# A change to a kernel

A Trainium2 kernel in Tile for eight cores. Each change is traced through the code before it is run; then its result is given, and at the end why.

## The inputs

From the reference program:

~~~python
kernel_name = 'mk_vit_tower_d1_tok_img1024_r4_b172aa'
~~~

The reference program's inputs, by name, type and shape, before any split over the cores:

~~~text
x: bfloat16 [8, 256, 256, 1]
L0_tok_Wa: bfloat16 [1024, 1]
L0_tok_ba: bfloat16 [1]
L0_tok_Wd1: bfloat16 [3072, 3]
L0_tok_bd1: bfloat16 [3]
L0_tok_Wd2: bfloat16 [12288, 3]
L0_tok_bd2: bfloat16 [3]
L0_tok_Wd3: bfloat16 [49152, 3]
L0_tok_bd3: bfloat16 [3]
L0_attn_A: bfloat16 [64]
L0_attn_Wb: bfloat16 [256, 64]
L0_attn_bb: bfloat16 [64]
L0_attn_Wc: bfloat16 [64, 256]
L0_attn_bc: bfloat16 [256]
L0_attn_Wd: bfloat16 [256, 256]
L0_attn_bd: bfloat16 [256]
L0_attn_Wdelta: bfloat16 [256, 64]
L0_attn_bdelta: bfloat16 [64]
L0_ffn_clip_x: bfloat16 [1]
L0_ffn_clip_down: bfloat16 [1]
L0_ffn_w_gate: bfloat16 [704, 256]
L0_ffn_w_up: bfloat16 [704, 256]
L0_ffn_w_down: bfloat16 [256, 704]
~~~

## The kernel

This version passes the check below.

~~~python
import ml_dtypes
import numpy as np
import concourse.bass as bass
from concourse import mybir
BF = mybir.dt.bfloat16
F32 = mybir.dt.float32
I8 = mybir.dt.int8
F16 = mybir.dt.float16
F32R = mybir.dt.float32r
ALU = mybir.AluOpType
ACT = mybir.ActivationFunctionType
AX = mybir.AxisListType
ALLC = ("core_a", "core_b", "hbm")
GROUPS = [list(range(8))]
def input_shard_spec():
    return {
        "x": (ALLC, None, None, None),
        "L0_ffn_w_gate": (ALLC, None),
        "L0_ffn_w_up": (ALLC, None),
        "L0_ffn_w_down": (ALLC, None),
    }
def _consts():
    S = np.zeros((256, 128), np.float32)
    sc = np.zeros((256,), np.float32)
    low = np.zeros((256,), np.float32)
    for base, lvl, high in ((0, 1, 0), (64, 1, 1), (128, 2, 0), (160, 2, 1), (192, 3, 0), (224, 3, 1)):
        w = 1 << lvl
        for i in range(128 // w):
            S[base + i, i * w:(i + 1) * w] = 1.0
            if high:
                S[base + i, i * w + w // 2:(i + 1) * w] = -1.0
            sc[base + i] = 2.0 ** -lvl
            low[base + i] = 1 - high
    c1 = (S * sc[:, None]).T
    salh = np.zeros((128, 2, 256), np.float32)
    sb = np.zeros((128, 2, 128), np.float32)
    for l in range(2):
        s = S[l * 128:(l + 1) * 128]
        lo = low[l * 128:(l + 1) * 128][:, None]
        salh[:, l, :128] = s * lo
        salh[:, l, 128:] = s * (1 - lo)
        sb[:, l] = s
    mask = np.zeros((128, 208), np.float32)
    sel = np.zeros((128, 4, 9), np.float32)
    for p in range(128):
        q = p % 32
        mask[p, q * 3:q * 3 + 3] = 2
        if p < 64 or q < 16:
            mask[p, 96 + q * 3:96 + q * 3 + 3] = 4 if p < 64 else 8
        if 64 <= p < 80:
            mask[p, 192 + p - 64] = 8
        blk = p // 32
        if p >= 64:
            sel[p, 0, 1] = 1
        sel[p, 1, 0 if p < 64 else 2] = 1
        if blk in (1, 3):
            sel[p, 2, 4] = 1
        if blk == 2:
            sel[p, 2, 6] = 1
        sel[p, 3, 3 if blk in (0, 2) else 5] = 1
    bsel = np.zeros((128, 128), np.float32)
    bsel[0, :] = 1
    bsel[1, :64] = 1
    bsel[2, 64:] = 1
    c2 = np.concatenate([salh.reshape(128, 512), sb.reshape(128, 256), mask, np.eye(128, dtype=np.float32), sel.reshape(128, 36), bsel], axis=1)
    return c1.astype(ml_dtypes.bfloat16), c2.astype(np.float16)
def kernel(tc, ins, outs):
    nc = tc.nc
    out = outs[0]
    x = ins["x"]
    c1_np, c2_np = _consts()
    def I(n):
        h = ins[n]
        return h[tuple(slice(None) for _ in h.shape)]
    c1_d = nc.inline_tensor(c1_np, name="haar_fwd")
    c2_d = nc.inline_tensor(c2_np, name="haar_inv")
    id_d = nc.inline_tensor(np.eye(128, dtype=np.float32), name="ident_f32")
    V, A, P, T = nc.vector, nc.scalar, nc.gpsimd, nc.tensor
    with tc.sbuf_pool(name="sb", bufs=1) as sb, tc.psum_pool(name="ps", bufs=1) as ps, tc.manual_schedule():
        def st(shape, dt=F32, name=None):
            return sb.tile(shape, dt, name=name)
        def bank(k, dt=F32, shape=(128, 512), name=None):
            return ps.tile(list(shape), dt, tag=f"bank{k}", name=name or f"bank{k}")
        X = st([128, 2, 256], BF, "X")
        nc.sync.dma_start(out=X[:], in_=x[0, :, :, 0].rearrange("(r p) c -> p r c", p=128))
        ST = st([128, 256], BF, "ST")
        nc.sync.dma_start(out=ST[:], in_=c1_d[:, :])
        W1 = st([128, 2, 2, 2, 64, 3], BF, "W1")
        W23 = st([128, 768], BF, "W23")
        Wa = st([128, 2, 2, 16], BF, "Wa")
        nhalf = st([128, 1], F32, "nhalf")
        V.memset(nhalf[:], -0.5)
        V.memset(W1[0:64, :, 0], 0.0)
        P.memset(W23[:], 0.0)
        V.memset(Wa[:], 0.0)
        W2 = W23[0:64, :].rearrange("p (R h C n j) -> p R h C n j", R=2, h=2, C=2, j=3)
        W3 = W23[64:128, 0:384].rearrange("p (R h C n j) -> p R h C n j", R=2, h=2, C=2, j=3)
        d3 = I("L0_tok_Wd3").rearrange("(b R i C n) j -> b i R (C n j)", b=3, R=2, i=64, C=2)
        d2 = I("L0_tok_Wd2").rearrange("(b R i C n) j -> b i R (C n j)", b=3, R=2, i=32, C=2)
        d1 = I("L0_tok_Wd1").rearrange("(b R i C n) j -> b i R (C n j)", b=3, R=2, i=16, C=2)
        da = I("L0_tok_Wa").rearrange("(R i C n) o -> i R (C n o)", R=2, i=16, C=2)
        def wdst(w, r0, n, hf):
            return w[r0:r0 + n, :, hf].rearrange("p R C n j -> p R (C n j)")
        C2 = st([128, 512 + 256 + 208 + 128 + 36 + 128], F16, "C2")
        SaLH = C2[:, 0:512]
        Sb = C2[:, 512:768].rearrange("p (l n) -> p l n", l=2)
        maskC = C2[:, 768:976]
        identb = C2[:, 976:1104]
        selC = C2[:, 1104:1140].rearrange("p (k e) -> p k e", k=4)
        bsel = C2[:, 1140:1268]
        brow = st([128, 9], BF, "brow")
        V.memset(brow[:], 0.0)
        V.memset(brow[0:1, 8:9], -1e30)
        Wc = st([128, 256], F32R, "Wc")
        V.memset(Wc[64:128, :].bitcast(F32), 0.0)
        Wg = st([88, 2, 256], BF, "Wg")
        Wdn = st([32, 704], BF, "Wdn")
        clip = st([128, 2], BF, "clip")
        hv = st([64, 3], BF, "hv")
        identf = st([128, 128], F32, "identf")
        Wdb = st([128, 2, 128], F32R, "Wdb")
        Wd = st([128, 2, 256], F32R, "Wd")
        nc.sync.dma_start(out=wdst(W1, 64, 64, 0), in_=d3[0])
        nc.sync.dma_start(out=wdst(W1, 0, 64, 1), in_=d3[1])
        nc.sync.dma_start(out=wdst(W1, 64, 64, 1), in_=d3[2])
        nc.sync.dma_start(out=C2[:], in_=c2_d[:, :])
        nc.sync.dma_start(out=Wg[:, 0, :], in_=I("L0_ffn_w_gate"))
        nc.sync.dma_start(out=Wg[:, 1, :], in_=I("L0_ffn_w_up"))
        nc.sync.dma_start(out=Wdn[:], in_=I("L0_ffn_w_down"))
        nc.sync.dma_start(out=brow[0:1, 0:3], in_=I("L0_tok_bd3").unsqueeze(0))
        nc.sync.dma_start(out=brow[1:2, 3:6], in_=I("L0_tok_bd2").unsqueeze(0))
        nc.sync.dma_start(out=brow[2:3, 3:6], in_=I("L0_tok_bd1").unsqueeze(0))
        nc.sync.dma_start(out=brow[0:1, 6:7], in_=I("L0_tok_ba").unsqueeze(0))
        nc.sync.dma_start(out=clip[:, 0:1], in_=I("L0_ffn_clip_x").unsqueeze(0).to_broadcast([128, 1]))
        nc.sync.dma_start(out=clip[:, 1:2], in_=I("L0_ffn_clip_down").unsqueeze(0).to_broadcast([128, 1]))
        nc.sync.dma_start(out=hv[:, 2:3], in_=I("L0_attn_A").unsqueeze(1))
        nc.sync.dma_start(out=hv[:, 0:1], in_=I("L0_attn_bdelta").unsqueeze(1))
        nc.sync.dma_start(out=hv[:, 1:2], in_=I("L0_attn_bb").unsqueeze(1))
        nc.sync.dma_start(out=identf[:], in_=id_d[:, :])
        for (w, d, q) in ((W2, d2, 32), (W3, d1, 16)):
            P.dma_start(out=wdst(w, 32, q, 0), in_=d[0])
            P.dma_start(out=wdst(w, 0, q, 1), in_=d[1])
            P.dma_start(out=wdst(w, 32, q, 1), in_=d[2])
        P.dma_start(out=Wa[64:80].rearrange("p R C n -> p R (C n)"), in_=da)
        P.dma_start(out=Wdb[:, :, 0:64], in_=I("L0_attn_Wdelta").rearrange("(k p) h -> p k h", p=128))
        P.dma_start(out=Wdb[:, :, 64:128], in_=I("L0_attn_Wb").rearrange("(k p) h -> p k h", p=128))
        P.dma_start(out=Wd[:], in_=I("L0_attn_Wd").rearrange("(k p) d -> p k d", p=128))
        P.dma_start(out=Wc[0:64, :], in_=I("L0_attn_Wc"))
        P.dma_start(out=Wc[64:65, :], in_=I("L0_attn_bc").unsqueeze(0))
        P.dma_start(out=Wc[65:66, :], in_=I("L0_attn_bd").unsqueeze(0))
        ones = st([128, 128], F32, "ones")
        V.memset(ones[:], 1.0)
        half = st([128, 128], F32, "half")
        V.memset(half[:], 0.0)
        V.memset(half[0:64, 0:64], 1.0)
        V.memset(half[64:128, 64:128], 1.0)
        Z23 = st([128, 2, 2, 128], F16, "Z23")
        V.memset(Z23[:], 0.0)
        Z23r = st([128, 2, 2, 128], F32R, "Z23r")
        V.memset(Z23r[:].bitcast(F32), 0.0)
        warm = st([128, 1], F32, "warm")
        A.activation(warm[:], nhalf[:], ACT.Exp)
        STr = st([128, 256], F32R, "STr")
        V.tensor_copy(STr[:], ST[:])
        Y = st([128, 2, 2, 256], F32R, "Y")
        for C in range(2):
            yp = bank(C, name="yp")
            for R in range(2):
                T.matmul(yp[:, R * 256:(R + 1) * 256], lhsT=X[:, R, C * 128:(C + 1) * 128], rhs=ST[:], start=True, stop=True)
            if C == 0:
                A.copy(Y[:, C].rearrange("p r n -> p (r n)"), yp[:])
            else:
                V.tensor_copy(Y[:, C].rearrange("p r n -> p (r n)"), yp[:])
        Z1 = st([128, 2, 2, 128], F16, "Z1")
        Z1r = st([128, 2, 2, 128], F32R, "Z1r")
        zp1 = bank(2, name="zp1")
        zp2 = bank(3, name="zp2")
        for C in range(2):
            for R in range(2):
                b = R * 2 + C
                T.matmul(zp1[:, b * 128:(b + 1) * 128], lhsT=Y[:, C, R, 0:128], rhs=STr[:, 0:128], start=True, stop=True)
                T.matmul(zp2[:, b * 128:(b + 1) * 128], lhsT=Y[:, C, R, 128:256], rhs=STr[:, 128:256], start=True, stop=True)
        SaLHr = st([128, 512], F32R, "SaLHr")
        V.tensor_copy(SaLHr[:], SaLH)
        A.copy(Z1[:].rearrange("p r c n -> p (r c n)"), zp1[:])
        A.copy(Z1r[:].rearrange("p r c n -> p (r c n)"), zp1[:])
        zp2v = zp2[:].rearrange("p (r c n) -> p (r c) n", r=2, c=2)
        for z in (Z23, Z23r):
            zv = z[:].rearrange("p r c n -> p (r c) n")
            V.tensor_copy(zv[0:64, :, 0:64], zp2v[0:64, :, 0:64])
            V.tensor_copy(zv[64:128, :, 64:128], zp2v[64:128, :, 64:128])
        wmx = st([88, 2], F32, "wmx")
        V.tensor_reduce(out=wmx[:], in_=Wg[:], axis=AX.X, op=ALU.max, apply_absolute_value=True)
        dmx = st([32, 1], F32, "dmx")
        V.tensor_reduce(out=dmx[:], in_=Wdn[:], axis=AX.X, op=ALU.max, apply_absolute_value=True)
        winv = st([88, 2], F32, "winv")
        V.reciprocal(winv[:], wmx[:])
        dinv = st([32, 1], F32, "dinv")
        V.reciprocal(dinv[:], dmx[:])
        V.tensor_scalar(out=winv[:], in0=winv[:], scalar1=127.0, scalar2=None, op0=ALU.mult)
        V.tensor_scalar(out=dinv[:], in0=dinv[:], scalar1=127.0, scalar2=None, op0=ALU.mult)
        tm = st([128, 208], F32, "tm")
        V.memset(tm[:, 192:208], 0.0)
        tp = bank(4, name="tp")
        for g in range(4):
            gs = slice(32 * g, 32 * g + 32)
            for b in range(4):
                R, C = b // 2, b % 2
                n0 = 32 * (g % 2)
                T.matmul(tp[gs, 0:96], lhsT=Z1[:, R, C, gs], rhs=W1[:, R, g // 2, C, n0:n0 + 32, :].rearrange("p n j -> p (n j)"),
                         start=(b == 0), stop=(b == 3), tile_position=(0, 32 * g), skip_group_check=True)
        U1 = st([128, 4, 256], F32R, "U1")
        U23 = st([128, 4, 256], F32R, "U23")
        def inverse_rows(l, Z, U):
            for h in range(2):
                up = bank((1, 5, 6, 7)[l * 2 + h], name="up")
                for q in range(2):
                    b = 2 * h + q
                    T.matmul(up[:, q * 256:(q + 1) * 256], lhsT=Z[:, b // 2, b % 2, :], rhs=SaLHr[:, l * 256:(l + 1) * 256], start=True, stop=True)
                A.copy(U[:, 2 * h:2 * h + 2].rearrange("p b n -> p (b n)"), up[:])
        inverse_rows(0, Z1r, U1)
        for g in range(4):
            gs = slice(32 * g, 32 * g + 32)
            w = 96 if g < 2 else 48
            for b in range(4):
                R, C = b // 2, b % 2
                o = ((R * 2 + g % 2) * 2 + C) * w
                T.matmul(tp[gs, 96:192], lhsT=Z23[:, R, C, gs], rhs=W23[:, o:o + 96],
                         start=(b == 0), stop=(b == 3), tile_position=(0, 32 * g), skip_group_check=True)
        for b in range(4):
            R, C = b // 2, b % 2
            T.matmul(tp[64:96, 192:208], lhsT=Z23[:, R, C, 64:96], rhs=Wa[:, R, C, :],
                     start=(b == 0), stop=(b == 3), tile_position=(0, 64), skip_group_check=True)
        inverse_rows(1, Z23r, U23)
        V.tensor_tensor(out=tm[:, 0:192], in0=tp[:, 0:192], in1=maskC[:, 0:192], op=ALU.mult)
        V.tensor_tensor(out=tm[64:96, 192:208], in0=tp[64:96, 192:208], in1=maskC[64:96, 192:208], op=ALU.mult)
        rs = st([128, 7], F32, "rs")
        V.tensor_reduce(out=rs[:, 0:6].rearrange("p (l j) -> p l j", l=2), in_=tm[:, 0:192].rearrange("p (l n j) -> p l j n", l=2, j=3), axis=AX.X, op=ALU.add)
        V.tensor_reduce(out=rs[:, 6:7], in_=tm[:, 192:208], axis=AX.X, op=ALU.add)
        wq = st([88, 2, 256], I8, "wq")
        wdq = st([88, 2, 256], F16, "wdq")
        for g in range(2):
            P.tensor_scalar(out=wq[:, g], in0=Wg[:, g], scalar1=winv[:, g:g + 1], scalar2=None, op0=ALU.mult)
        for g in range(2):
            P.tensor_scalar(out=wdq[:, g], in0=wq[:, g], scalar1=wmx[:, g:g + 1], scalar2=None, op0=ALU.mult)
        dq = st([32, 704], I8, "dq")
        ddq = st([32, 704], F16, "ddq")
        lg = bank(0, name="lg")
        T.matmul(lg[:, 0:9], lhsT=bsel, rhs=brow[:], start=True, stop=False, skip_group_check=True)
        T.matmul(lg[:, 0:3], lhsT=ones[:], rhs=rs[:, 0:3], start=False, stop=False, skip_group_check=True)
        T.matmul(lg[:, 3:7], lhsT=half[:], rhs=rs[:, 3:7], start=False, stop=True, skip_group_check=True)
        cf = st([128, 2], F32, "cf")
        V.tensor_copy(cf[:], clip[:])
        hvf = st([64, 3], F32, "hvf")
        V.tensor_copy(hvf[:], hv[:])
        cge = st([128, 2], F32, "cge")
        V.tensor_scalar(out=cge[:], in0=cf[:], scalar1=0.0, scalar2=None, op0=ALU.is_ge)
        capt = st([64, 256], F32, "capt")
        V.memset(capt[:], 20.0)
        cpos = st([128, 2], F32, "cpos")
        A.activation(cpos[:], cf[:], ACT.Abs)
        ce = st([128, 2], F32, "ce")
        A.activation(ce[:], cpos[:], ACT.Exp, scale=-1.0)
        lgv = lg[:, 0:9].rearrange("p (g s) -> p g s", s=3)
        mx = st([128, 3], F32, "mx")
        V.tensor_reduce(out=mx[:], in_=lgv, axis=AX.X, op=ALU.max)
        dl = st([128, 3, 3], F32, "dl")
        V.tensor_tensor(out=dl[:], in0=lgv, in1=mx[:].unsqueeze(2).to_broadcast([128, 3, 3]), op=ALU.subtract)
        ex = st([128, 3, 3], F32, "ex")
        A.activation(ex[:], dl[:], ACT.Exp)
        apos = st([64, 1], F32, "apos")
        A.activation(apos[:], hvf[:, 2:3], ACT.Softplus)
        sm = st([128, 3], F32, "sm")
        V.tensor_reduce(out=sm[:], in_=ex[:], axis=AX.X, op=ALU.add)
        e4 = st([128, 4, 9], F32, "e4")
        V.tensor_tensor(out=e4[:], in0=ex[:].rearrange("p g s -> p (g s)").unsqueeze(1).to_broadcast([128, 4, 9]), in1=selC, op=ALU.mult)
        sr = st([128, 3], F32, "sr")
        V.reciprocal(sr[:], sm[:])
        w4 = st([128, 4, 9], F32, "w4")
        V.tensor_tensor(out=w4[:].rearrange("p k (g s) -> p k g s", s=3), in0=e4[:].rearrange("p k (g s) -> p k g s", s=3),
                        in1=sr[:].unsqueeze(1).unsqueeze(3).to_broadcast([128, 4, 3, 3]), op=ALU.mult)
        wt = st([128, 4], F32, "wt")
        V.tensor_reduce(out=wt[:], in_=w4[:], axis=AX.X, op=ALU.add)
        WS = []
        for k, l in ((0, 0), (1, 0), (3, 1), (2, 1)):
            w = st([128, 128], F32R, f"WS{k}")
            V.tensor_scalar(out=w[:], in0=Sb[:, l, :], scalar1=wt[:, k:k + 1], scalar2=None, op0=ALU.mult)
            WS.append(w)
        A.activation(dq[:], Wdn[:], ACT.Copy, scale=dinv[:])
        V.tensor_scalar(out=ddq[:], in0=dq[:], scalar1=dmx[:], scalar2=None, op0=ALU.mult)
        H = [bank(2, shape=(128, 256), name="H0"), bank(3, shape=(128, 256), name="H1")]
        for R in range(2):
            for i, (U, o) in enumerate(((U1, 0), (U1, 128), (U23, 128), (U23, 0))):
                for C in range(2):
                    T.matmul(H[R][:, C * 128:(C + 1) * 128], lhsT=U[:, R * 2 + C, o:o + 128], rhs=WS[i][:], start=(i == 0 and C == 0), stop=False, skip_group_check=True)
        wtp = bank(5, F16, (128, 1024), name="wtp")
        for g in range(2):
            for k in range(2):
                T.transpose(wtp[:, (g * 2 + k) * 88:(g * 2 + k + 1) * 88], wdq[:, g, k * 128:(k + 1) * 128], identb[0:88, 0:88])
        for k in range(6):
            n = 128 if k < 5 else 64
            T.transpose(wtp[0:n, 512 + k * 32:512 + (k + 1) * 32], ddq[:, k * 128:k * 128 + n], identb[0:32, 0:32])
        def layernorm(dst, tag):
            mv = st([128, 2, 2], F32, "mv" + tag)
            rstd = st([128, 2], F32, "rstd" + tag)
            ve = st([128, 2], F32, "ve" + tag)
            bs = st([128, 2, 6], F32, "bs" + tag)
            for R in range(2):
                V.bn_stats(bs[:, R], H[R][:])
            for R in range(2):
                V.bn_aggr(mv[:, R, :], bs[:, R])
            for R in range(2):
                V.tensor_scalar(out=ve[:, R:R + 1], in0=mv[:, R, 1:2], scalar1=1e-5, scalar2=None, op0=ALU.add)
                P.tensor_tensor(out=rstd[:, R:R + 1], in0=ve[:, R:R + 1], in1=nhalf[:], op=ALU.pow)
            for R in range(2):
                V.tensor_scalar(out=dst[:, R, :], in0=H[R][:], scalar1=mv[:, R, 0:1], scalar2=rstd[:, R:R + 1], op0=ALU.subtract, op1=ALU.mult)
        GU = st([128, 4, 768], F16, "GU")
        WDN = st([128, 6, 256], F16, "WDN")
        wgT = st([128, 4, 88], F16, "wgT")
        wdT = st([128, 6, 32], F16, "wdT")
        P.memset(wdT[64:128, 5, :], 0.0)
        P.memset(GU[:, :, 704:768], 0.0)
        cs = st([64, 257], F32, "cs")
        P.memset(cs[:, 0:1], 0.0)
        hT = st([128, 256], F32R, "hT")
        P.memset(hT[64:128, :].bitcast(F32), 1.0)
        xn = st([128, 2, 256], F32, "xn")
        layernorm(xn, "a")
        xnT = st([128, 2, 256], F32R, "xnT")
        for R in range(2):
            xp = bank((4, 6)[R], name="xp")
            for k in range(2):
                T.transpose(xp[:, k * 128:(k + 1) * 128], xn[:, R, k * 128:(k + 1) * 128], identf[:])
            A.copy(xnT[:, :, R * 128:(R + 1) * 128], xp[:, 0:256].rearrange("p (k t) -> p k t", k=2))
        V.tensor_copy(wgT[:].rearrange("p a i -> p (a i)"), wtp[:, 0:352])
        V.tensor_copy(wdT[:, 0:5, :].rearrange("p k d -> p (k d)"), wtp[:, 512:672])
        V.tensor_copy(wdT[0:64, 5, :], wtp[0:64, 672:704])
        with tc.collective(replica_groups=GROUPS, shared_outs=[GU[:], WDN[:]], sems=2) as cc:
            i1 = cc.remote_dma_broadcast_einops(GU[:, :, 0:704], wgT[:], remote_sem=cc.sems[0], repeat="R p a i -> S p a (R i)")
            i2 = cc.remote_dma_broadcast_einops(WDN[:], wdT[:], remote_sem=cc.sems[1], repeat="R p k d -> S p k (R d)")
            cc.wait_inc(cc.sems[0], i1, acquire=[GU[:]])
            cc.wait_inc(cc.sems[1], i2, acquire=[WDN[:]])
        anegs = st([64, 1], F32, "anegs")
        V.tensor_scalar(out=anegs[:], in0=apos[:], scalar1=-1.0, scalar2=None, op0=ALU.mult)
        cap = st([64, 1], F32, "cap")
        V.reciprocal(cap[:], apos[:])
        V.tensor_scalar(out=capt[:], in0=capt[:], scalar1=cap[:], scalar2=None, op0=ALU.mult)
        zd, zB = bank(0, shape=(64, 256), name="zd"), bank(1, shape=(64, 256), name="zB")
        for h, z in enumerate((zd, zB)):
            for k in range(2):
                T.matmul(z[:], lhsT=Wdb[:, k, h * 64:(h + 1) * 64], rhs=xnT[:, k, :], start=(k == 0), stop=(k == 1))
        for R in range(2):
            for k in range(2):
                T.matmul(H[R][:], lhsT=xnT[:, k, R * 128:(R + 1) * 128], rhs=Wd[:, k, :], start=False, stop=False, skip_group_check=True)
        dt_ = st([64, 256], F32, "delta")
        A.activation(dt_[:], zd[:], ACT.Softplus, bias=hvf[:, 0:1])
        A.activation(warm[0:64, :], dt_[:, 0:1], ACT.Exp)
        V.tensor_tensor_scan(out=cs[:, 1:257], data0=dt_[:], data1=capt[:], initial=0.0, op0=ALU.add, op1=ALU.min)
        df = st([64, 256], F32, "df")
        V.tensor_tensor(out=df[:], in0=cs[:, 1:257], in1=cs[:, 0:256], op=ALU.subtract)
        rr = st([64, 256], F32, "rr")
        A.activation(rr[:], df[:], ACT.Exp, scale=anegs[:])
        bbar = st([64, 256], F32, "bbar")
        V.scalar_tensor_tensor(out=bbar[:], in0=zB[:], scalar=hvf[:, 1:2], in1=dt_[:], op0=ALU.add, op1=ALU.mult)
        V.tensor_tensor_scan(out=hT[0:64, :], data0=bbar[:], data1=rr[:], initial=0.0, op0=ALU.add, op1=ALU.mult)
        for R in range(2):
            T.matmul(H[R][:], lhsT=hT[:, R * 128:(R + 1) * 128], rhs=Wc[:], start=False, stop=True, skip_group_check=True)
        cd = st([128, 2], F32, "cd")
        V.tensor_scalar(out=cd[:], in0=ce[:], scalar1=1.0, scalar2=None, op0=ALU.add)
        cn = st([128, 2], F32, "cn")
        V.tensor_tensor(out=cn[:], in0=ce[:], in1=cge[:], op=ALU.max)
        V.reciprocal(cd[:], cd[:])
        sig = st([128, 2], F32, "sig")
        V.scalar_tensor_tensor(out=sig[:], in0=cn[:], scalar=1.0 / 127.0, in1=cd[:], op0=ALU.mult, op1=ALU.mult)
        identS = st([128, 2, 128], F32, "identS")
        def global_scale(pm, j, tag, bk):
            tpm = bank(bk, name="tpm" + tag)
            T.matmul(tpm[:, 0:128], lhsT=pm[:].to_broadcast([128, 128]), rhs=identS[:, j], start=True, stop=True)
            g1 = st([128, 1], F32, "g1" + tag)
            V.tensor_reduce(out=g1[:], in_=tpm[:, 0:128], axis=AX.X, op=ALU.max)
            ev = st([128, 8], F32, "ev" + tag)
            with tc.collective(replica_groups=GROUPS, shared_outs=[ev[:]], sems=1) as cc:
                inc = cc.remote_dma_broadcast_einops(ev[:], g1[:], remote_sem=cc.sems[0], repeat="R p c -> S p (R c)")
                cc.wait_inc(cc.sems[0], inc, acquire=[ev[:]])
            s = st([128, 1], F32, "s" + tag)
            V.tensor_reduce(out=s[:], in_=ev[:], axis=AX.X, op=ALU.max)
            inv = st([128, 1], F32, "inv" + tag)
            V.reciprocal(inv[:], s[:])
            s127 = st([128, 1], F32, "s127" + tag)
            V.tensor_scalar(out=s127[:], in0=s[:], scalar1=1.0 / 127.0, scalar2=None, op0=ALU.mult)
            return s127, inv
        xm = st([128, 2, 256], F32, "xm")
        layernorm(xm, "b")
        h2 = st([128, 2, 256], F32, "h2")
        for R in range(2):
            A.copy(h2[:, R], H[R][:])
        A.activation(warm[:], h2[:, 0, 0:1], ACT.Silu)
        pm2 = st([128, 2], F32, "pm2")
        xt = bank(5, name="xt")
        for R in range(2):
            V.tensor_reduce(out=pm2[:, R:R + 1], in_=xm[:, R], axis=AX.X, op=ALU.max, apply_absolute_value=True)
            A.activation(identS[:, R], identf[:], ACT.Copy, scale=sig[:, R:R + 1])
            for k in range(2):
                T.transpose(xt[:, k * 256 + R * 128:k * 256 + (R + 1) * 128], xm[:, R, k * 128:(k + 1) * 128], identf[:])
        pmx = st([128, 1], F32, "pmx")
        V.tensor_reduce(out=pmx[:], in_=pm2[:], axis=AX.X, op=ALU.max)
        sx, ix = global_scale(pmx, 0, "x", 4)
        xq8 = st([128, 2, 256], I8, "xq8")
        xq = st([128, 2, 256], F16, "xq")
        V.tensor_scalar(out=xq8[:, 0], in0=xt[:, 0:256], scalar1=ix[:], scalar2=None, op0=ALU.mult)
        A.activation(xq8[:, 1], xt[:, 256:512], ACT.Copy, scale=ix[:])
        V.tensor_copy(xq[:, 0], xq8[:, 0])
        A.copy(xq[:, 1], xq8[:, 1])
        hh = st([128, 6, 256], F32, "hh")
        hm = st([128, 4], F32, "hm")
        chunks = ((0, 2, 0, 1), (2, 2, 6, 7), (4, 1, 2, 2), (5, 1, 3, 3))
        for c, (k0, nk, bg, bu) in enumerate(chunks):
            if bg == bu:
                bb = bank(bg, name=f"gu{c}")
                gp, upp = bb[:, 0:256], bb[:, 256:512]
            else:
                gp, upp = bank(bg, name=f"g{c}")[:], bank(bu, name=f"u{c}")[:]
            for k in range(2):
                for dst, a in ((gp, 0), (upp, 1)):
                    for t in range(nk):
                        kt = k0 + t
                        T.matmul(dst[:, t * 256:(t + 1) * 256], lhsT=GU[:, a * 2 + k, kt * 128:(kt + 1) * 128], rhs=xq[:, k, :], start=(k == 0 and t == 0 and (a == 0 or bg != bu)), stop=(k == 1), skip_group_check=True)
            sg = st([128, nk * 256], F32, f"sg{c}")
            A.activation(sg[:], gp, ACT.Silu, scale=sx[:])
            V.scalar_tensor_tensor(out=hh[:, k0:k0 + nk, :].rearrange("p t n -> p (t n)"), in0=upp, scalar=sx[:], in1=sg[:], op0=ALU.mult, op1=ALU.mult)
            if c:
                j0, jn = chunks[c - 1][:2]
                V.tensor_reduce(out=hm[:, c - 1:c], in_=hh[:, j0:j0 + jn, :].rearrange("p t n -> p (t n)"), axis=AX.X, op=ALU.max, apply_absolute_value=True)
        V.tensor_reduce(out=hm[:, 3:4], in_=hh[:, 5, :], axis=AX.X, op=ALU.max, apply_absolute_value=True)
        pmh = st([128, 1], F32, "pmh")
        V.tensor_reduce(out=pmh[:], in_=hm[:], axis=AX.X, op=ALU.max)
        sh, ih = global_scale(pmh, 1, "h", 4)
        hq8 = st([128, 6, 256], I8, "hq8")
        hqb = st([128, 6, 256], F16, "hqb")
        fo = [bank(R, shape=(128, 256), name=f"fo{R}") for R in range(2)]
        V.tensor_scalar(out=hq8[:, 0:2], in0=hh[:, 0:2], scalar1=ih[:], scalar2=None, op0=ALU.mult)
        A.activation(hq8[:, 2:4], hh[:, 2:4], ACT.Copy, scale=ih[:])
        V.tensor_scalar(out=hq8[:, 4:6], in0=hh[:, 4:6], scalar1=ih[:], scalar2=None, op0=ALU.mult)
        V.tensor_copy(hqb[:, 0:2], hq8[:, 0:2])
        A.copy(hqb[:, 2:4], hq8[:, 2:4])
        V.tensor_copy(hqb[:, 4:6], hq8[:, 4:6])
        ob = st([128, 2, 256], BF, "ob")
        for kt in (0, 1, 4, 5, 2, 3):
            for R in range(2):
                T.matmul(fo[R][:], lhsT=hqb[:, kt, R * 128:(R + 1) * 128], rhs=WDN[:, kt, :], start=(kt == 0), stop=(kt == 3))
        for R in range(2):
            V.scalar_tensor_tensor(out=ob[:, R], in0=fo[R][:], scalar=sh[:], in1=h2[:, R], op0=ALU.mult, op1=ALU.add)
        E = [st([128, 8, 256], BF, f"E{R}") for R in range(2)]
        with tc.collective(replica_groups=GROUPS, shared_outs=[E[0][:], E[1][:]], sems=2) as cc:
            inc = [cc.remote_dma_broadcast_einops(E[R][:], ob[:, R], remote_sem=cc.sems[R], repeat="R p c -> S p R c") for R in range(2)]
            for R in range(2):
                cc.wait_inc(cc.sems[R], inc[R], acquire=[E[R][:]])
        for R in range(2):
            for b in range(0, 8, 4):
                nc.sync.dma_start(out=out[b:b + 4, R * 128:(R + 1) * 128].rearrange("b p c -> p b c"), in_=E[R][:, b:b + 4, :])
~~~

## The check

Each version is built for the chip and then run in the instruction-level simulator with its race detector on. The run must end, and the outputs must be finite and agree with the reference within bounds. A version can fail by a data race, a semaphore race, a deadlock, NaN or inf, wrong values, a read of memory that it has not written, or a refusal by the build. The simulator fills memory that was never written with NaN and refuses most reads of bytes that still belong to an earlier tile. Tile gives a tile its slot at its first write; tiles of one tag take their slots in the order in which the code first writes them, while other ready work may be reordered; a deadlock over slots is found when the kernel is built.

## Change 1, to the kernel above

~~~diff
--- before.py
+++ after.py
@@ -81,6 +81,12 @@
             return sb.tile(shape, dt, name=name)
         def bank(k, dt=F32, shape=(128, 512), name=None):
             return ps.tile(list(shape), dt, tag=f"bank{k}", name=name or f"bank{k}")
+        zz = st([128, 512], BF, "zz")
+        V.memset(zz[:], 0.0)
+        junk = bank(7, name="junk")
+        def fill(n):
+            for _ in range(n):
+                T.matmul(junk[:], lhsT=zz[:, 0:128], rhs=zz[:], start=True, stop=True, skip_group_check=True)
         X = st([128, 2, 256], BF, "X")
         nc.sync.dma_start(out=X[:], in_=x[0, :, :, 0].rearrange("(r p) c -> p r c", p=128))
         ST = st([128, 256], BF, "ST")
@@ -162,6 +168,7 @@
         A.activation(warm[:], nhalf[:], ACT.Exp)
         STr = st([128, 256], F32R, "STr")
         V.tensor_copy(STr[:], ST[:])
+        fill(5)
         Y = st([128, 2, 2, 256], F32R, "Y")
         for C in range(2):
             yp = bank(C, name="yp")
@@ -171,6 +178,7 @@
                 A.copy(Y[:, C].rearrange("p r n -> p (r n)"), yp[:])
             else:
                 V.tensor_copy(Y[:, C].rearrange("p r n -> p (r n)"), yp[:])
+        fill(2)
         Z1 = st([128, 2, 2, 128], F16, "Z1")
         Z1r = st([128, 2, 2, 128], F32R, "Z1r")
         zp1 = bank(2, name="zp1")
@@ -189,16 +197,7 @@
             zv = z[:].rearrange("p r c n -> p (r c) n")
             V.tensor_copy(zv[0:64, :, 0:64], zp2v[0:64, :, 0:64])
             V.tensor_copy(zv[64:128, :, 64:128], zp2v[64:128, :, 64:128])
-        wmx = st([88, 2], F32, "wmx")
-        V.tensor_reduce(out=wmx[:], in_=Wg[:], axis=AX.X, op=ALU.max, apply_absolute_value=True)
-        dmx = st([32, 1], F32, "dmx")
-        V.tensor_reduce(out=dmx[:], in_=Wdn[:], axis=AX.X, op=ALU.max, apply_absolute_value=True)
-        winv = st([88, 2], F32, "winv")
-        V.reciprocal(winv[:], wmx[:])
-        dinv = st([32, 1], F32, "dinv")
-        V.reciprocal(dinv[:], dmx[:])
-        V.tensor_scalar(out=winv[:], in0=winv[:], scalar1=127.0, scalar2=None, op0=ALU.mult)
-        V.tensor_scalar(out=dinv[:], in0=dinv[:], scalar1=127.0, scalar2=None, op0=ALU.mult)
+        fill(2)
         tm = st([128, 208], F32, "tm")
         V.memset(tm[:, 192:208], 0.0)
         tp = bank(4, name="tp")
@@ -213,7 +212,7 @@
         U23 = st([128, 4, 256], F32R, "U23")
         def inverse_rows(l, Z, U):
             for h in range(2):
-                up = bank((1, 5, 6, 7)[l * 2 + h], name="up")
+                up = bank((1, 5, 6, 0)[l * 2 + h], name="up")
                 for q in range(2):
                     b = 2 * h + q
                     T.matmul(up[:, q * 256:(q + 1) * 256], lhsT=Z[:, b // 2, b % 2, :], rhs=SaLHr[:, l * 256:(l + 1) * 256], start=True, stop=True)
@@ -237,30 +236,31 @@
         rs = st([128, 7], F32, "rs")
         V.tensor_reduce(out=rs[:, 0:6].rearrange("p (l j) -> p l j", l=2), in_=tm[:, 0:192].rearrange("p (l n j) -> p l j n", l=2, j=3), axis=AX.X, op=ALU.add)
         V.tensor_reduce(out=rs[:, 6:7], in_=tm[:, 192:208], axis=AX.X, op=ALU.add)
-        wq = st([88, 2, 256], I8, "wq")
-        wdq = st([88, 2, 256], F16, "wdq")
-        for g in range(2):
-            P.tensor_scalar(out=wq[:, g], in0=Wg[:, g], scalar1=winv[:, g:g + 1], scalar2=None, op0=ALU.mult)
-        for g in range(2):
-            P.tensor_scalar(out=wdq[:, g], in0=wq[:, g], scalar1=wmx[:, g:g + 1], scalar2=None, op0=ALU.mult)
-        dq = st([32, 704], I8, "dq")
-        ddq = st([32, 704], F16, "ddq")
-        lg = bank(0, name="lg")
+        wmx = st([88, 2], F32, "wmx")
+        V.tensor_reduce(out=wmx[:], in_=Wg[:], axis=AX.X, op=ALU.max, apply_absolute_value=True)
+        winv = st([88, 2], F32, "winv")
+        V.reciprocal(winv[:], wmx[:])
+        lg = bank(5, name="lg")
         T.matmul(lg[:, 0:9], lhsT=bsel, rhs=brow[:], start=True, stop=False, skip_group_check=True)
         T.matmul(lg[:, 0:3], lhsT=ones[:], rhs=rs[:, 0:3], start=False, stop=False, skip_group_check=True)
         T.matmul(lg[:, 3:7], lhsT=half[:], rhs=rs[:, 3:7], start=False, stop=True, skip_group_check=True)
+        fill(6)
         cf = st([128, 2], F32, "cf")
         V.tensor_copy(cf[:], clip[:])
         hvf = st([64, 3], F32, "hvf")
         V.tensor_copy(hvf[:], hv[:])
         cge = st([128, 2], F32, "cge")
-        V.tensor_scalar(out=cge[:], in0=cf[:], scalar1=0.0, scalar2=None, op0=ALU.is_ge)
+        P.tensor_scalar(out=cge[:], in0=cf[:], scalar1=0.0, scalar2=None, op0=ALU.is_ge)
         capt = st([64, 256], F32, "capt")
-        V.memset(capt[:], 20.0)
+        P.memset(capt[:], 20.0)
         cpos = st([128, 2], F32, "cpos")
         A.activation(cpos[:], cf[:], ACT.Abs)
         ce = st([128, 2], F32, "ce")
         A.activation(ce[:], cpos[:], ACT.Exp, scale=-1.0)
+        cd = st([128, 2], F32, "cd")
+        P.tensor_scalar(out=cd[:], in0=ce[:], scalar1=1.0, scalar2=None, op0=ALU.add)
+        cn = st([128, 2], F32, "cn")
+        P.tensor_tensor(out=cn[:], in0=ce[:], in1=cge[:], op=ALU.max)
         lgv = lg[:, 0:9].rearrange("p (g s) -> p g s", s=3)
         mx = st([128, 3], F32, "mx")
         V.tensor_reduce(out=mx[:], in_=lgv, axis=AX.X, op=ALU.max)
@@ -286,13 +286,36 @@
             w = st([128, 128], F32R, f"WS{k}")
             V.tensor_scalar(out=w[:], in0=Sb[:, l, :], scalar1=wt[:, k:k + 1], scalar2=None, op0=ALU.mult)
             WS.append(w)
+        winv127 = st([88, 2], F32, "winv127")
+        V.tensor_scalar(out=winv127[:], in0=winv[:], scalar1=127.0, scalar2=None, op0=ALU.mult)
+        dmx = st([32, 1], F32, "dmx")
+        V.tensor_reduce(out=dmx[:], in_=Wdn[:], axis=AX.X, op=ALU.max, apply_absolute_value=True)
+        dinv = st([32, 1], F32, "dinv")
+        V.reciprocal(dinv[:], dmx[:])
+        V.tensor_scalar(out=dinv[:], in0=dinv[:], scalar1=127.0, scalar2=None, op0=ALU.mult)
+        wq = st([88, 2, 256], I8, "wq")
+        wdq = st([88, 2, 256], F16, "wdq")
+        for g in range(2):
+            P.tensor_scalar(out=wq[:, g], in0=Wg[:, g], scalar1=winv127[:, g:g + 1], scalar2=None, op0=ALU.mult)
+        for g in range(2):
+            P.tensor_scalar(out=wdq[:, g], in0=wq[:, g], scalar1=wmx[:, g:g + 1], scalar2=None, op0=ALU.mult)
+        dq = st([32, 704], I8, "dq")
+        ddq = st([32, 704], F16, "ddq")
+        crec = st([128, 2], F32, "crec")
+        V.reciprocal(crec[:], cd[:])
+        sig = st([128, 2], F32, "sig")
+        V.scalar_tensor_tensor(out=sig[:], in0=cn[:], scalar=1.0 / 127.0, in1=crec[:], op0=ALU.mult, op1=ALU.mult)
+        identS = st([128, 2, 128], F32, "identS")
         A.activation(dq[:], Wdn[:], ACT.Copy, scale=dinv[:])
+        for j in range(2):
+            A.activation(identS[:, j], identf[:], ACT.Copy, scale=sig[:, j:j + 1])
         V.tensor_scalar(out=ddq[:], in0=dq[:], scalar1=dmx[:], scalar2=None, op0=ALU.mult)
         H = [bank(2, shape=(128, 256), name="H0"), bank(3, shape=(128, 256), name="H1")]
         for R in range(2):
             for i, (U, o) in enumerate(((U1, 0), (U1, 128), (U23, 128), (U23, 0))):
                 for C in range(2):
                     T.matmul(H[R][:, C * 128:(C + 1) * 128], lhsT=U[:, R * 2 + C, o:o + 128], rhs=WS[i][:], start=(i == 0 and C == 0), stop=False, skip_group_check=True)
+        fill(4)
         wtp = bank(5, F16, (128, 1024), name="wtp")
         for g in range(2):
             for k in range(2):
@@ -340,6 +363,7 @@
             i2 = cc.remote_dma_broadcast_einops(WDN[:], wdT[:], remote_sem=cc.sems[1], repeat="R p k d -> S p k (R d)")
             cc.wait_inc(cc.sems[0], i1, acquire=[GU[:]])
             cc.wait_inc(cc.sems[1], i2, acquire=[WDN[:]])
+        fill(2)
         anegs = st([64, 1], F32, "anegs")
         V.tensor_scalar(out=anegs[:], in0=apos[:], scalar1=-1.0, scalar2=None, op0=ALU.mult)
         cap = st([64, 1], F32, "cap")
@@ -352,6 +376,7 @@
         for R in range(2):
             for k in range(2):
                 T.matmul(H[R][:], lhsT=xnT[:, k, R * 128:(R + 1) * 128], rhs=Wd[:, k, :], start=False, stop=False, skip_group_check=True)
+        fill(6)
         dt_ = st([64, 256], F32, "delta")
         A.activation(dt_[:], zd[:], ACT.Softplus, bias=hvf[:, 0:1])
         A.activation(warm[0:64, :], dt_[:, 0:1], ACT.Exp)
@@ -365,17 +390,11 @@
         V.tensor_tensor_scan(out=hT[0:64, :], data0=bbar[:], data1=rr[:], initial=0.0, op0=ALU.add, op1=ALU.mult)
         for R in range(2):
             T.matmul(H[R][:], lhsT=hT[:, R * 128:(R + 1) * 128], rhs=Wc[:], start=False, stop=True, skip_group_check=True)
-        cd = st([128, 2], F32, "cd")
-        V.tensor_scalar(out=cd[:], in0=ce[:], scalar1=1.0, scalar2=None, op0=ALU.add)
-        cn = st([128, 2], F32, "cn")
-        V.tensor_tensor(out=cn[:], in0=ce[:], in1=cge[:], op=ALU.max)
-        V.reciprocal(cd[:], cd[:])
-        sig = st([128, 2], F32, "sig")
-        V.scalar_tensor_tensor(out=sig[:], in0=cn[:], scalar=1.0 / 127.0, in1=cd[:], op0=ALU.mult, op1=ALU.mult)
-        identS = st([128, 2, 128], F32, "identS")
-        def global_scale(pm, j, tag, bk):
+        def global_scale(pm, j, tag, bk, nfill, nfill2):
+            fill(nfill)
             tpm = bank(bk, name="tpm" + tag)
             T.matmul(tpm[:, 0:128], lhsT=pm[:].to_broadcast([128, 128]), rhs=identS[:, j], start=True, stop=True)
+            fill(nfill2)
             g1 = st([128, 1], F32, "g1" + tag)
             V.tensor_reduce(out=g1[:], in_=tpm[:, 0:128], axis=AX.X, op=ALU.max)
             ev = st([128, 8], F32, "ev" + tag)
@@ -389,6 +408,7 @@
             s127 = st([128, 1], F32, "s127" + tag)
             V.tensor_scalar(out=s127[:], in0=s[:], scalar1=1.0 / 127.0, scalar2=None, op0=ALU.mult)
             return s127, inv
+        fill(7)
         xm = st([128, 2, 256], F32, "xm")
         layernorm(xm, "b")
         h2 = st([128, 2, 256], F32, "h2")
@@ -399,12 +419,11 @@
         xt = bank(5, name="xt")
         for R in range(2):
             V.tensor_reduce(out=pm2[:, R:R + 1], in_=xm[:, R], axis=AX.X, op=ALU.max, apply_absolute_value=True)
-            A.activation(identS[:, R], identf[:], ACT.Copy, scale=sig[:, R:R + 1])
             for k in range(2):
                 T.transpose(xt[:, k * 256 + R * 128:k * 256 + (R + 1) * 128], xm[:, R, k * 128:(k + 1) * 128], identf[:])
         pmx = st([128, 1], F32, "pmx")
         V.tensor_reduce(out=pmx[:], in_=pm2[:], axis=AX.X, op=ALU.max)
-        sx, ix = global_scale(pmx, 0, "x", 4)
+        sx, ix = global_scale(pmx, 0, "x", 4, 1, 10)
         xq8 = st([128, 2, 256], I8, "xq8")
         xq = st([128, 2, 256], F16, "xq")
         V.tensor_scalar(out=xq8[:, 0], in0=xt[:, 0:256], scalar1=ix[:], scalar2=None, op0=ALU.mult)
@@ -413,7 +432,7 @@
         A.copy(xq[:, 1], xq8[:, 1])
         hh = st([128, 6, 256], F32, "hh")
         hm = st([128, 4], F32, "hm")
-        chunks = ((0, 2, 0, 1), (2, 2, 6, 7), (4, 1, 2, 2), (5, 1, 3, 3))
+        chunks = ((0, 2, 0, 1), (2, 2, 6, 4), (4, 1, 2, 2), (5, 1, 3, 3))
         for c, (k0, nk, bg, bu) in enumerate(chunks):
             if bg == bu:
                 bb = bank(bg, name=f"gu{c}")
@@ -434,7 +453,7 @@
         V.tensor_reduce(out=hm[:, 3:4], in_=hh[:, 5, :], axis=AX.X, op=ALU.max, apply_absolute_value=True)
         pmh = st([128, 1], F32, "pmh")
         V.tensor_reduce(out=pmh[:], in_=hm[:], axis=AX.X, op=ALU.max)
-        sh, ih = global_scale(pmh, 1, "h", 4)
+        sh, ih = global_scale(pmh, 1, "h", 5, 6, 10)
         hq8 = st([128, 6, 256], I8, "hq8")
         hqb = st([128, 6, 256], F16, "hqb")
         fo = [bank(R, shape=(128, 256), name=f"fo{R}") for R in range(2)]
~~~

### Trace

1. The hunks in order.
- New `zz` [128,512] BF, a V memset, `junk` in tag bank7, and `fill(n)`, which writes `junk`.
- `fill(5)` before the Y matmuls, `fill(2)` after them, `fill(2)` before `tp`. The `wmx`/`dmx`/`winv`/`dinv` block leaves this place.
- `inverse_rows`: last bank 7 becomes 0.
- `wmx`, `winv` return after `rs`; `wq`, `wdq`, `dq`, `ddq` go later; `lg` moves from bank 0 to bank 5; `fill(6)`.
- `cge` and `capt` move to P; `cd`, `cn` are computed early on P.
- After WS: `winv127`, `dmx`, `dinv`, `wq`, `wdq`, `dq`, `ddq`, `crec`, `sig`, `identS` for both j; `fill(4)` after the H matmuls.
- `fill(2)` after the weight broadcast, `fill(6)` after the Wd matmuls, the old `cd`/`cn`/`sig` block gone.
- `global_scale` takes `nfill`, `nfill2`; `fill(7)` before the second layernorm; the identS write in the R loop is gone.
- Chunk 1 uses banks 6 and 4; `tpmh` uses bank 5.

2. Is the filler matmul legal? `lhsT=zz[:, 0:128]` is 128x128 bf16, `rhs=zz[:]` is 128x512 bf16, and the output is 512 fp32 columns, 2048 bytes, exactly one bank. `V.memset(zz[:], 0.0)` writes all of both operands before the first fill. K is 128 on both sides. The result is 0, finite, and nothing reads `junk`.

3. Bank 7 slot. `junk` is first written in `fill(5)` and last in `fill(nfill2)` of the "h" call, so it holds bank 7 for nearly the whole kernel. Does any other tile ask for tag bank7? The former users were `up` with l=1,h=1 and `u1`. The new tuples are `(1, 5, 6, 0)` and `(2, 2, 6, 4)`; `xp` uses 4 and 6, `tpm` 4 and 5, and `fo` 0 and 1. None names 7, so no tile waits for `junk` to be released.

4. Bank 0. Order of first writes: `yp` C=0, `up` (l=1,h=1), `zd`, `g0`, `fo0`. `yp` is read by `A.copy(Y[:, 0]...)`, long before `inverse_rows(1, Z23r, U23)`. That `up` is read by `A.copy(U[:, 2:4]...)` immediately. `zd` is read last by the Softplus, `g0` by the Silu. Each successor is first written after the last read in code order, so waits point backwards only. `lg` no longer sits between them.

5. Bank 5. Order: `up` (l=0,h=1), `lg`, `wtp`, `xt`, `tpmh`. `up` is read by its A.copy before the `lg` matmul. `lg` is read by the `mx` reduce and the `dl` subtract, both before WS, and `wtp` is first written after the H matmuls. `wtp`'s last read is `V.tensor_copy(wdT[0:64, 5, :], ...)`, ahead of `xt`. Does `xt` outlive its place? It spans the whole "x" `global_scale`, but that call uses bank 4. Its last reads are `V.tensor_scalar(out=xq8[:, 0]...)` and `A.activation(xq8[:, 1]...)`, both before the chunks and so before `tpmh`. No cycle forms.

6. Banks 4 and 6. Bank 4: `tp` (read by the two `tm` multiplies), `xp` R=0 (read by `A.copy(xnT...)`), `tpmx` (read by the g1 reduce), `u1` (read by the `hh` op). `tpmx` is done before chunk 1 begins. Bank 6: `up`, `xp` R=1, `g1` of chunk 1. The `name=f"g{c}"` tile and the SBUF tile `g1x` differ in name and pool.

7. Chunk 1 by hand: k0=2, nk=2, bg=6, bu=4. At k=0,t=0 `start` is true for gp and upp separately, since bg != bu. At t=1 columns 256:512 have clear bits and are overwritten; at k=1 all accumulate. The GU slices are kt=2,3. The sums match the old ones.

8. Do fillers disturb open groups? H0 and H1 in banks 2 and 3 stay open across `fill(4)`, `fill(2)` and `fill(6)`. As the Trainium skill's PSUM page has it, a start matmul clears bits only in its own 2 KiB bank, and that is bank 7. The partial sums in banks 2 and 3 survive. The `lg` group is closed before `fill(6)`, and in any case lies in bank 5. Bank 7 sees TensorE alone, whose matmuls start and complete in program order, so no collision and no unordered write.

9. Moved quantization. First read of `winv127` is in `wq`, after its V write: (1/wmx)*127, the same product as the former in-place one. `wdq` uses `wmx`, unmodified. `dinv` is reciprocal then times 127, written before `A.activation(dq[:], ..., scale=dinv[:])`; `ddq` reads `dq` and `dmx`. `wdq` and `ddq` are both written before the `wtp` transposes. `Wg` and `Wdn` come from DMAs issued at the top. No name is read before its definition.

10. Moved clip chain. `cd` = ce+1 and `cn` = max(ce, cge) now run on P, then `crec` = 1/cd and `sig` = cn/127*crec. The removed form reciprocated `cd` in place; the value is equal. Are the P operands legal? All are SBUF fp32 [128,2]; no PSUM operand appears. P reads `cge`, which P itself wrote, and Tile places the wait for this read. `capt` [64,256] is memset on P, then scaled on V by `cap`; Tile places that wait. The Trainium skill does not list which comparison ops P takes; nothing printed rules out `is_ge`.

11. `identS`. It was written in the R loop before `global_scale`; now `for j in range(2)` writes both halves after `sig`. The tpm matmul reads `identS[:, j]`: j=0 takes clip_x's scale and j=1 takes clip_down's, as before. `identf` is loaded by DMA at the top. The R loop retains its transposes with `identf`.

12. Could queues block one another? New P work waits on `cf` (V) and `ce` (A); `wq` waits on `winv127` (V), which sits behind WS; T's transposes wait for `wdq`. V's WS work waits on the earlier T `lg` matmuls. Under `tc.manual_schedule()` every such dependency points to an earlier line, so the graph has no loop. The fills stand outside the `tc.collective` blocks and touch no shared output, so the ev, GU and WDN waits keep their counts.

13. Shared interface and space. The moved V ops have inputs starting at partition 0, so the differing-quadrant hang condition is not met. Growth is `zz` 1024 bytes plus two [*,2] tiles, while the large tiles stay well below 208 KiB.

14. Weighing. No fault was found. The riskiest new access is the long-lived `junk` beside the rearranged tags, with `xt` in bank 5 held across the first `global_scale`; `sx, ix = global_scale(pmx, 0, "x", 4, 1, 10)` keeps that call off bank 5, and the bank tuples name no 7. A residual doubt is the builder's acceptance of the comparison on P. The forecast is that the version passes.

Verdict before the run: it passes the check (chance of passing: 90 in 100).

### Result

The version was refused by the build.

~~~text
AssertionError: tensor_tensor on nc.gpsimd: max with in0 dt.float32, in1 dt.float32 and out dt.float32 has no Pool-engine datapath: with a floating-point out the Pool engine runs only pow, or add, subtract and mult on floating-point inputs (neuron-cc: NCC_IBIR766 "the Pool engine only supports pow/add/subtract/mult for float TensorTensor", or NCC_IXCG966 / NCC_IXCG083 when in0 is a 32- or 64-bit integer); use nc.vector.tensor_tensor
~~~

## Trying a fix

The message refuses a `tensor_tensor` on `nc.gpsimd` whose op is `max`, with in0, in1 and out all float32: with a floating-point out, the Pool engine runs only pow, or add, subtract and mult. The line is `P.tensor_tensor(out=cn[:], in0=ce[:], in1=cge[:], op=ALU.max)`, since `cn`, `ce` and `cge` are all F32 tiles. The change set it off: the removed block computed `cn` with `V.tensor_tensor`. Step 10 of the trace checked the memory of the Pool operands and doubted only `is_ge`. The other Pool `tensor_tensor`, in `layernorm`, uses pow, which is allowed; the moved `cge` and `cd` are `tensor_scalar` instructions, a form this message does not name. A repair can give this `max` an engine that runs it as a `tensor_tensor`. Vector at the same place keeps the early computation of `cn`, and `cge` and `cd` can stay on Pool.

~~~diff
--- before.py
+++ after.py
@@ -261,5 +261,5 @@
         P.tensor_scalar(out=cd[:], in0=ce[:], scalar1=1.0, scalar2=None, op0=ALU.add)
         cn = st([128, 2], F32, "cn")
-        P.tensor_tensor(out=cn[:], in0=ce[:], in1=cge[:], op=ALU.max)
+        V.tensor_tensor(out=cn[:], in0=ce[:], in1=cge[:], op=ALU.max)
         lgv = lg[:, 0:9].rearrange("p (g s) -> p g s", s=3)
         mx = st([128, 3], F32, "mx")
~~~

Vector ran this same float32 `max` in the passing kernel, so the refusal goes away. `ce` comes from ScalarE and `cge` from Pool; both are written on earlier lines, so the new waits of Vector point backwards and no loop can form. No tile or bank is added. The remaining risk is a second refusal behind the first, chiefly `is_ge` in a Pool `tensor_scalar`, which the build had already passed when it stopped at this line. Chance of passing: 88 in 100.

The patched version passed the check.

The run confirms that `max` on Pool was the build's objection and that nothing was hidden behind it; the patched version was not run on a chip. The patch cures the fault: the same maximum is computed on an engine that runs it. It gives up Pool for `cn`, and the Vector queue now waits for `ce` and `cge` ahead of the `mx` reduce. Just before `sig`, which reads `cn`, would also serve.

## Why change 1 failed

The rule that decides the case is the builder's: what a Pool `tensor_tensor` may compute depends on the op together with the dtypes of the output and the inputs, and a breach is refused while the program is being built. The message makes no exception for operands in SBUF. Before the change the maximum stood on `V`, outside that rule. `P.tensor_scalar` with `ALU.is_ge` and with `ALU.add` remains in the patched version, so neither of those instructions is refused.

The trace in hindsight. Step 10 went wrong. It asked "Are the P operands legal?" and answered with memory, dtype and shape: "All are SBUF fp32 [128,2]; no PSUM operand appears." The pair of op and instruction was never tested for `max`. Its only doubt about an op, "nothing printed rules out `is_ge`", fell on an instruction that the patched version keeps. Step 14 repeated that doubt, ranked bank 7 and bank 5 as the riskiest places, and forecast wrongly that the version passes.

The printed code gave a cue, though not a proof: the only Pool `tensor_tensor` in the first kernel is the layernorm's `op=ALU.pow`, while `max` stood on `V`. To be certain before the run takes knowledge of the builder's rule.

The bank, start-flag and value checks in steps 2 to 9 are borne out by the patched version, which keeps those lines.

To carry over. When an elementwise op moves from the Vector engine to Pool, check the ALU op together with the instruction form and dtypes: by the message, a Pool `tensor_tensor` with floating-point output takes only pow, or add, subtract and mult on floating-point inputs, so a `tensor_tensor` with `max` and a floating-point output cannot go to Pool.
